# A change to a kernel

A Trainium2 kernel in raw Bass. Each change is traced through the code before it is run; then its result is given, and at the end why.

## The inputs

From the reference program:

~~~python
kernel_name = 'mk_cond_resid_d2_seqx_r2_6278c0'
_drawn_inputs = setup_inputs
def setup_inputs(seed: int=0):
    np.random.seed(seed)
    _w = jnp.asarray
    def _rec_inputs():
        import jax
        import jax.numpy as jnp
        _rk = jax.random.key(seed)
        x = -7.109e-05 + 0.9999 * jax.random.normal(jax.random.fold_in(_rk, 1), (32, 128, 2048), jnp.float32)
        _lenS = 128 - jax.random.randint(jax.random.fold_in(_rk, 7), (32,), 0, max(1, 128 // 4) + 1, jnp.int32)
        _lenS2 = 128 - jax.random.randint(jax.random.fold_in(_rk, 8), (32,), 0, max(1, 128 // 4) + 1, jnp.int32)
        itok_B_0_15 = jax.random.randint(jax.random.fold_in(_rk, 11), (32,), 0, 16, jnp.int32)
        itok_B_3_7 = jax.random.randint(jax.random.fold_in(_rk, 12), (32,), 3, 8, jnp.int32)
        return (x, itok_B_0_15, itok_B_3_7)
    x, itok_B_0_15, itok_B_3_7 = _rec_inputs()
    def _L0_cond_setup():
        import jax, jax.numpy as jnp
        import numpy as np
        B, C, T = (64, 128, 2048)
        S, D = (16, 128)
        key = jax.random.key(seed)
        k1, k2, k3 = jax.random.split(key, 3)
        x = jax.random.normal(k1, (B, C, T), dtype=jnp.float32)
        condition = jax.random.randint(k2, (B,), 0, S, dtype=jnp.int64)
        bound = float(np.sqrt(6.0 / C))
        weights = jax.random.uniform(k3, (S, C, D), dtype=jnp.float32, minval=-bound, maxval=bound)
        return {'x': x, 'condition': condition, 'weights': weights}
    _L0_cond_all = _L0_cond_setup()
    _L0_cond_in = {k: v for k, v in _L0_cond_all.items() if k in ('weights',)}
    del _L0_cond_all
    def _L1_cond_setup():
        import jax, jax.numpy as jnp
        import numpy as np
        MAX_LORAS, OUT, IN = (8, 2048, 2048)
        B, S = (4, 1024)
        key = jax.random.key(seed)
        k1, k2, k3 = jax.random.split(key, 3)
        x = jax.random.normal(k1, (B, S, IN), dtype=jnp.float32)
        weight = jax.random.normal(k2, (MAX_LORAS, OUT, IN), dtype=jnp.float32) * 0.02
        adapter_ids = jax.random.randint(k3, (B,), 0, MAX_LORAS, dtype=jnp.int32)
        return {'x': x, 'weight': weight, 'adapter_ids': adapter_ids}
    _L1_cond_all = _L1_cond_setup()
    _L1_cond_in = {k: v for k, v in _L1_cond_all.items() if k in ('weight',)}
    del _L1_cond_all
    return {'x': x, 'itok_B_0_15': itok_B_0_15, 'itok_B_3_7': itok_B_3_7, 'L0_cond_weights': _L0_cond_in['weights'], 'L1_cond_weight': _L1_cond_in['weight']}
def setup_inputs(seed=0):
    import zlib
    import numpy as np
    out = dict(_drawn_inputs(seed))
    spreads = {}
    factors = {}
    for name, (base, spread) in spreads.items():
        noise = np.random.default_rng([zlib.crc32(name.encode()), seed]).standard_normal(out[name].shape)
        drawn = base * np.exp(spread * noise) if base else spread * noise
        out[name] = jnp.asarray(drawn.astype(out[name].dtype))
    for name, factor in factors.items():
        out[name] = (out[name] * factor).astype(out[name].dtype)
    return out
~~~

## The kernel

This version passes the check below. Lines that stand in the diff are not repeated here, as marked.

~~~python
from contextlib import ExitStack
import concourse.bass as bass
from concourse import mybir
F32 = mybir.dt.float32
F32R = mybir.dt.float32r
I32 = mybir.dt.int32
ALU = mybir.AluOpType
COPY = mybir.ActivationFunctionType.Copy
AX_X = mybir.AxisListType.X
ds = bass.ds
P = 128
B = 32
T = 2048
NC = 512
CHUNKS = T // NC
STEPS = CHUNKS * B
KB = T // P
SQ = 32
QUAD = P // SQ
PIECES = 4
# ... lines 21 to 27 stand in the diff
    ctx = ExitStack()
    with ctx:
        def sb(name, shape, dt=F32):
            return ctx.enter_context(nc.sbuf_tensor(name, shape, dt))
        def ps(name, shape):
            return ctx.enter_context(nc.psum_tensor(name, shape, F32))
        def sem(name):
            return ctx.enter_context(nc.semaphore(name))
        y_dram = nc.dram_tensor("y_scratch", (B, P, T), F32, kind="Internal").ap()
        w_high = sb("w_high", [P, 2 * WBUF], F32R)
        w_low = sb("w_low", [P, 2 * WBUF], F32R)
        w_nat = [sb(f"w_nat{s}", [P, OA * PF]) for s in range(2)]
        w_turn = sb("w_turn", [P, KP * NC])
        y_high = [sb(f"y_high{s}", [P, KB * P], F32R) for s in range(2)]
# ... lines 42 to 73 stand in the diff
        sort_mm = sem("sort_mm")
        group_tables = sem("group_tables")
# ... lines 76 to 85 stand in the diff
        y_high_made = sem("y_high_made")
        y_raw_made = sem("y_raw_made")
        y_split = sem("y_split")
        y_stored = sem("y_stored")
        gemm_done = sem("gemm_done")
# ... lines 91 to 107 stand in the diff
                    sp.wait_ge(w_turned, q * PIECES + m + 1)
                    for b in range(QUAD):
# ... lines 110 to 115 stand in the diff
            nc.gpsimd.iota(chunk_seq.rearrange("p (c b) -> p c b", b=B), [[256, CHUNKS], [1, B]], channel_multiplier=0,
                           allow_small_or_imprecise_dtypes=True).then_inc(consts_made, 1)
            nc.gpsimd.iota(counting, [[1, P]], channel_multiplier=0,
                           allow_small_or_imprecise_dtypes=True).then_inc(consts_made, 1)
            nc.gpsimd.iota(part_i[:], [[0, 1]], channel_multiplier=1).then_inc(consts_made, 1)
            pool.wait_ge(consts_made, 1)
# ... lines 122 to 230 stand in the diff
        def _(dve):
            done = [0]
            def link(instruction):
                done[0] += 1
                instruction.then_inc(sort_step, 1)
                dve.wait_ge(sort_step, done[0])
            dve.sem_inc(w_turned, 2)
            nc.vector.memset(cols[:], 0.0).then_inc(sort_step, 1)
            done[0] = 1
            dve.wait_ge(consts_made, 5)
            nc.vector.tensor_scalar(seq_i[:], part_i[:], B - 1, None, ALU.bitwise_and).then_inc(sort_step, 1)
            nc.vector.tensor_scalar(quad_i[:], part_i[:], P - B, None, ALU.bitwise_and).then_inc(sort_step, 1)
            done[0] += 2
# ... lines 244 to 348 stand in the diff
                blocks = seq[s][:].rearrange("c (m j r) -> c m r j", m=PIECES, r=KP)
                for k in range(KB):
                    last = nc.tensor.matmul(y_ps[:, k * P:(k + 1) * P], blocks[:, k // KP, k % KP, :], a0[s][:],
# ... lines 352 to 359 stand in the diff
                    if k % KP == 0:
                        pe.wait_ge(w_ready, q * PIECES + (k // KP + 1))
                    ys = y_high[s][:, k * P:(k + 1) * P]
                    nc.tensor.matmul(out_ps[s][:], ys, w_high[:, ds(at + k * NC, NC)], start=(k == 0), stop=False)
                    nc.tensor.matmul(out_ps[s][:], ys, w_low[:, ds(at + k * NC, NC)], start=False, stop=False)
                pe.wait_ge(y_split, t + 1)
                for k in range(KB):
                    ys = y_low[s][:, k * P:(k + 1) * P]
                    last = nc.tensor.matmul(out_ps[s][:], ys, w_high[:, ds(at + k * NC, NC)],
# ... lines 369 to 386 stand in the diff
    import concourse.bacc as bacc
    from concourse.bass_utils import run_bass_kernel_spmd
    nc = bacc.Bacc("TRN2", target_bir_lowering=False, num_devices=1, dynamic_dma_scratch_size=1024)
    arrays, args = {}, []
    for name in _INS:
        a = np.ascontiguousarray(inputs[name])
        arrays[f"in_{name}"] = a
        args.append(nc.dram_tensor(f"in_{name}", a.shape, mybir.dt.from_np(a.dtype), kind="ExternalInput").ap())
    args.append(nc.dram_tensor("out", (B, P, T), F32, kind="ExternalOutput").ap())
    build(nc, *args)
    r = run_bass_kernel_spmd(nc, [arrays], core_ids=[0])
    return r.results[0]["out"]
~~~

## The check

Each version is built for the chip and then run in the instruction-level simulator with its race detector on. The run must end, and the outputs must be finite and agree with the reference within bounds. A version can fail by a data race, a semaphore race, a deadlock, NaN or inf, wrong values, a read of memory that it has not written, or a refusal by the build. The simulator fills memory that was never written with NaN and refuses most reads of bytes that still belong to an earlier tile.

## Change 1, to the kernel above

~~~diff
--- before.py
+++ after.py
@@ -21,7 +21,9 @@
 KP = KB // PIECES
 PF = SQ * KP
 OA = NC // SQ
+TURN = 6
 WBUF = KB * NC
+HALF = KP * NC // 2
 MAXQ = 32
 DMA = 16
 def build(nc, x, cond, adapter, w0, w1, out):
@@ -42,32 +44,32 @@
         y_low = [sb(f"y_low{s}", [P, KB * P], F32R) for s in range(2)]
         seq = [sb(f"seq{s}", [P, T]) for s in range(2)]
         y_raw = sb("y_raw", [P, KB * P])
+        ring = [*seq, y_raw]
         a0 = [sb(f"a0_{s}", [P, P]) for s in range(2)]
         out_sb = [sb(f"out_sb{s}", [P, NC]) for s in range(2)]
         ident_zero = sb("ident_zero", [P, (2 * CHUNKS - 1) * P])
         ident = ident_zero[:, (CHUNKS - 1) * P:CHUNKS * P]
         chunk_seq, counting, key_row, not_before, at_step, own, before, before_group, hot = (
             y_raw[:, i * P:(i + 1) * P] for i in range(9))
-        at_group, past_group = hot[:, 0:MAXQ], hot[:, MAXQ:2 * MAXQ]
+        by_group = hot[:, 0:2 * MAXQ]
         part_i = sb("part_i", [P, 1], I32)
         seq_i = sb("seq_i", [P, 1], I32)
         quad_i = sb("quad_i", [P, 1], I32)
         ids_row = sb("ids_row", [P, B], I32)
         cond_i = sb("cond_i", [B, 1], I32)
         cols = sb("cols", [P, 16])
-        COL = {n: i for i, n in enumerate(
-            ["seq", "quad", "cond", "column", "key", "group_key", "rank", "start", "first", "row", "first_row",
-             "first_quad", "group", "group2", "one"])}
-        def col(name):
-            return cols[:, COL[name]:COL[name] + 1]
-        step_tab = sb("step_tab", [1, 3 * STEPS], I32)
-        group_of = sb("group_of", [1, STEPS], I32)
-        buffer_of = sb("buffer_of", [1, STEPS], I32)
-        group_tab = sb("group_tab", [1, 3 * MAXQ + 1], I32)
+        COLS = ["seq", "cond", "result", "group", "first_row", "first_eye", "one",
+                "quad", "key", "group_key", "rank", "start", "first", "row", "eye", "group2"]
+        def col(first, last=None):
+            return cols[:, COLS.index(first):COLS.index(last or first) + 1]
+        SEQ, COND, RESULT, GROUP = range(4)
+        step_tab = sb("step_tab", [4, STEPS], I32)
+        buffer_tab = sb("buffer_tab", [4, STEPS], I32)
+        ROW, EYE, FREE = range(3)
+        group_tab = sb("group_tab", [3, 2 * MAXQ + 2], I32)
         y_ps = ps("y_ps", [P, KB * P])
         out_ps = [ps(f"out_ps{s}", [P, NC]) for s in range(2)]
-        sort_ps = out_ps[1]
-        GROUP_PS, STEP_PS, OF_PS, TAB_PS = 0, 4, 4, 4
+        group_ps, group_tab_ps, step_ps = out_ps[1][:, 0:1], out_ps[1][0:3, P:P + 2 * MAXQ], out_ps[0][0:4, 0:STEPS]
         ids_loaded = sem("ids_loaded")
         consts_made = sem("consts_made")
         sort_step = sem("sort_step")
@@ -76,10 +78,12 @@
         step_tables = sem("step_tables")
         w_loaded = [sem(f"w_loaded{s}") for s in range(2)]
         w_diag = sem("w_diag")
+        w_half_turned = sem("w_half_turned")
         w_turned = sem("w_turned")
         w_rounded = sem("w_rounded")
         w_ready = sem("w_ready")
         seq_loaded = [sem(f"seq_loaded{s}") for s in range(2)]
+        y_loaded = [sem(f"y_loaded{r}") for r in range(3)]
         a_loaded = [sem(f"a_loaded{s}") for s in range(2)]
         a_ready = sem("a_ready")
         y_made = sem("y_made")
@@ -91,17 +95,20 @@
         out_free = sem("out_free")
         out_stored = [sem(f"out_stored{s}") for s in range(2)]
         block = ctx.enter_context(nc.Block())
-        def table(eng, tab, i, most, at=0):
-            return eng.value_load(tab[0:1, ds(i + at, 1)], min_val=0, max_val=most)
+        def by_step(eng, row, t, most, tab=step_tab):
+            return eng.value_load(tab[row:row + 1, ds(t, 1)], min_val=0, max_val=most)
+        def of_group(eng, row, q, most):
+            return eng.value_load(group_tab[row:row + 1, ds(q, 1)], min_val=0, max_val=most)
+        def count_groups(eng):
+            return by_step(eng, GROUP, STEPS - 1, MAXQ - 1) + 1
         @block.sync
         def _(sp):
             sp.dma_start(ids_row[:], adapter.partition_broadcast(P)).then_inc(ids_loaded, DMA)
             sp.dma_start(cond_i[:], cond.rearrange("(b o) -> b o", o=1)).then_inc(ids_loaded, DMA)
-            sp.wait_ge(step_tables, 1)
-            groups = sp.value_load(group_of[0:1, STEPS - 1:STEPS], min_val=3, max_val=MAXQ - 1) + 1
+            sp.wait_ge(group_tables, 1)
             rows = w1.rearrange("e o i -> (e o) i")
-            with sp.Fori(0, groups) as q:
-                row = table(sp, group_tab, q, rows.shape[0] - NC)
+            def load_group(q):
+                row = of_group(sp, ROW, q, rows.shape[0] - NC)
                 chunk = rows[ds(row, NC), :].rearrange("(a p) i -> p a i", p=SQ)
                 for m in range(PIECES):
                     s = m % 2
@@ -110,6 +117,10 @@
                         i0 = (m * QUAD + b) * PF
                         sp.dma_start(w_nat[s][b * SQ:(b + 1) * SQ, :].rearrange("p (a f) -> p a f", f=PF),
                                      chunk[:, :, i0:i0 + PF]).then_inc(w_loaded[s], DMA)
+            load_group(0)
+            sp.wait_ge(step_tables, 1)
+            with sp.Fori(1, count_groups(sp)) as q:
+                load_group(q)
         @block.gpsimd
         def _(pool):
             nc.gpsimd.memset(ident_zero[:], 0.0).then_inc(consts_made, 1)
@@ -122,109 +133,120 @@
             nc.gpsimd.affine_select(out=ident, in_=ident, compare_op=ALU.not_equal, fill=1.0, base=0,
                                     pattern=[[-1, P]], channel_multiplier=1).then_inc(consts_made, 1)
             pool.wait_ge(consts_made, 5)
-            def first_weights(t, s):
-                pool.wait_ge(a_loaded[s], (t - s) * (DMA // 2) + DMA)
+            def first_weights(p, s):
+                pool.wait_ge(a_loaded[s], (p + 1) * DMA)
                 nc.gpsimd.tensor_tensor(a0[s][:], a0[s][:], ident, ALU.add).then_inc(a_ready, 1)
             def low_part(t, s, raw):
                 pool.wait_ge(y_high_made, t + 1)
                 nc.gpsimd.tensor_tensor(y_low[s][:], raw, y_high[s][:], ALU.subtract).then_inc(y_split, 1)
-            def from_y_raw(t, s):
+            def low_part_0(t, s):
                 pool.wait_ge(y_raw_made, t + 1)
                 low_part(t, s, y_raw[:])
             first_weights(0, 0)
-            with pool.Fori(0, B - 2, 2) as t:
-                for s in range(2):
-                    first_weights(t + s + 1, 1 - s)
-                    from_y_raw(t + s, s)
-            first_weights(B - 1, 1)
-            from_y_raw(B - 2, 0)
-            from_y_raw(B - 1, 1)
-            with pool.Fori(B, STEPS - 1, 2) as t:
-                for s in range(2):
-                    low_part(t + s, s, seq[s][:])
+            with pool.Fori(0, B // 2 - 1) as p:
+                first_weights(p, 1)
+                low_part_0(2 * p, 0)
+                first_weights(p + 1, 0)
+                low_part_0(2 * p + 1, 1)
+            first_weights(B // 2 - 1, 1)
+            low_part_0(B - 2, 0)
+            low_part_0(B - 1, 1)
+            with pool.Fori(0, (STEPS - B) // TURN) as k:
+                for d in range(TURN):
+                    low_part(k * TURN + (B + d), d % 2, ring[d % 3][:])
         @block.scalar
         def _(act):
             act.sem_inc(out_free, 2)
-            def load_x(t, s):
-                b = table(act, step_tab, t, B - 1)
-                c = table(act, step_tab, t, w0.shape[0] - 1, STEPS)
+            def load_x(p, s):
+                b = by_step(act, SEQ, 2 * p + s, B - 1)
+                c = by_step(act, COND, 2 * p + s, w0.shape[0] - 1)
                 act.dma_start(seq[s][:], x[ds(b, 1), :, :].rearrange("o c t -> (o c) t")).then_inc(seq_loaded[s], DMA)
                 act.dma_start(a0[s][:], w0[ds(c, 1), :, :].rearrange("o c d -> (o c) d")).then_inc(a_loaded[s], DMA)
-            def load_y(t, s):
-                b = table(act, step_tab, t, B - 1)
-                act.dma_start(seq[s][:], y_dram[ds(b, 1), :, :].rearrange("o p n -> (o p) n")).then_inc(seq_loaded[s], DMA)
-            def high_part(t, s, raw, first=False):
+            def load_y(t, r):
+                b = by_step(act, SEQ, t, B - 1)
+                act.dma_start(ring[r][:], y_dram[ds(b, 1), :, :].rearrange("o p n -> (o p) n")).then_inc(y_loaded[r], DMA)
+            def take_y(t, s, first=False):
+                act.wait_ge(y_made, t + 1)
                 if not first:
                     act.wait_ge(gemm_done, t)
-                nc.scalar.activation(y_high[s][:], raw, COPY).then_inc(y_high_made, 1)
-            def take_y(t, s, first=False):
-                act.wait_ge(y_made, t + 1)
-                high_part(t, s, y_ps[:], first)
+                nc.scalar.activation(y_high[s][:], y_ps[:], COPY).then_inc(y_high_made, 1)
                 if not first:
                     act.wait_ge(y_stored, t * DMA)
                     act.wait_ge(y_split, t)
                 nc.scalar.activation(y_raw[:], y_ps[:], COPY).then_inc(y_raw_made, 1)
-                b = table(act, step_tab, t, B - 1)
+                b = by_step(act, SEQ, t, B - 1)
                 act.wait_ge(y_raw_made, t + 1)
                 act.dma_start(y_dram[ds(b, 1), :, :].rearrange("o p n -> (o p) n"), y_raw[:]).then_inc(y_stored, DMA)
-            def take_result(t, s, first=False):
-                b = table(act, step_tab, t, B - 1)
-                n0 = table(act, step_tab, t, T - NC, 2 * STEPS)
+            def take_result(p, s, first=False):
+                t = 2 * p + s
+                at = by_step(act, RESULT, t, B * P * T - NC)
                 if not first:
-                    act.wait_ge(out_stored[s], (t - s) * (DMA // 2))
+                    act.wait_ge(out_stored[s], p * DMA)
                 act.wait_ge(gemm_done, t + 2)
                 nc.scalar.activation(out_sb[s][:], out_ps[s][:], COPY).then_inc(out_free, 1)
                 act.wait_ge(out_free, t + 3)
-                act.dma_start(out[ds(b, 1), :, ds(n0, NC)].rearrange("o d n -> (o d) n"), out_sb[s][:])\
-                   .then_inc(out_stored[s], DMA)
-            def step_0(t, s, first=False):
-                act.wait_ge(y_made, t + 2)
-                load_x(t + 3, 1 - s)
-                take_y(t + 1, 1 - s)
-                take_result(t, s, first)
-            def step_n(t, s, load=True):
-                act.wait_ge(seq_loaded[1 - s], (t + s) * (DMA // 2) + DMA)
-                high_part(t + 1, 1 - s, seq[1 - s][:])
-                if load:
-                    act.wait_ge(y_split, t + 2)
-                    load_y(t + 3, 1 - s)
-                take_result(t, s)
+                act.dma_start(bass.AP(out.tensor, at, [[T, P], [1, NC]]), out_sb[s][:]).then_inc(out_stored[s], DMA)
             act.wait_ge(step_tables, 1)
             load_x(0, 0)
+            act.wait_ge(w_loaded[0], QUAD * DMA)
+            load_x(0, 1)
+            for m in range(PIECES):
+                for h in range(2):
+                    if h == 0:
+                        act.wait_ge(w_half_turned, m + 1)
+                    else:
+                        act.wait_ge(w_turned, m + 3)
+                    at = m * KP * NC + h * HALF
+                    nc.scalar.activation(w_high[:, at:at + HALF], w_turn[:, h * HALF:(h + 1) * HALF], COPY)\
+                        .then_inc(w_rounded, 1)
+                if m == 0:
+                    act.wait_ge(y_made, 1)
+                    load_x(1, 0)
+                    take_y(0, 0, first=True)
+            act.wait_ge(y_made, 2)
             load_x(1, 1)
-            act.wait_ge(y_made, 1)
+            take_y(1, 1)
+            take_result(0, 0, first=True)
+            act.wait_ge(y_made, 3)
             load_x(2, 0)
-            take_y(0, 0, first=True)
-            step_0(0, 0, first=True)
-            step_0(1, 1, first=True)
-            with act.Fori(2, B - 4, 2) as t:
-                step_0(t, 0)
-                step_0(t + 1, 1)
-            step_0(B - 4, 0)
+            take_y(2, 0)
+            take_result(0, 1, first=True)
+            with act.Fori(1, B // 2 - 2) as p:
+                act.wait_ge(y_made, 2 * p + 2)
+                load_x(p + 1, 1)
+                take_y(2 * p + 1, 1)
+                take_result(p, 0)
+                act.wait_ge(y_made, 2 * p + 3)
+                load_x(p + 2, 0)
+                take_y(2 * p + 2, 0)
+                take_result(p, 1)
+            p = B // 2 - 2
+            act.wait_ge(y_made, B - 2)
+            load_x(p + 1, 1)
+            take_y(B - 3, 1)
+            take_result(p, 0)
             for t in (B - 3, B - 2):
                 act.wait_ge(y_made, t + 2)
-                load_y(t + 3, 1 - t % 2)
-                take_y(t + 1, 1 - t % 2)
-                take_result(t, t % 2)
+                load_y(t + 3, (t + 3) % B)
+                take_y(t + 1, (t + 1) % 2)
+                take_result(t // 2, t % 2)
             act.wait_ge(y_stored, B * DMA)
-            with act.Fori(B - 1, STEPS - 4, 2) as t:
-                act_t = t
-                act.wait_ge(seq_loaded[0], (act_t + 1) * (DMA // 2) + DMA)
-                high_part(act_t + 1, 0, seq[0][:])
-                act.wait_ge(y_split, act_t + 2)
-                load_y(act_t + 3, 0)
-                take_result(act_t, 1)
-                act_t = t + 1
-                act.wait_ge(seq_loaded[1], (act_t) * (DMA // 2) + DMA)
-                high_part(act_t + 1, 1, seq[1][:])
-                act.wait_ge(y_split, act_t + 2)
-                load_y(act_t + 3, 1)
-                take_result(act_t, 0)
-            for t in (STEPS - 3, STEPS - 2):
-                act.wait_ge(seq_loaded[1 - t % 2], (t + 1) // 2 * DMA + DMA)
-                high_part(t + 1, 1 - t % 2, seq[1 - t % 2][:])
-                take_result(t, t % 2)
-            take_result(STEPS - 1, 1)
+            def later_step(k, d, load=True):
+                t = k * TURN + (B + d)
+                act.wait_ge(y_loaded[d % 3], (k * (TURN // 3) + (d // 3 + 1)) * DMA)
+                act.wait_ge(gemm_done, t)
+                nc.scalar.activation(y_high[d % 2][:], ring[d % 3][:], COPY).then_inc(y_high_made, 1)
+                if load:
+                    act.wait_ge(y_split, t)
+                    load_y(t + 2, (d + 2) % 3)
+                take_result(k * (TURN // 2) + (B + d - 1) // 2, (d + 1) % 2)
+            turns = (STEPS - B) // TURN
+            with act.Fori(0, turns - 1) as k:
+                for d in range(TURN):
+                    later_step(k, d)
+            for d in range(TURN):
+                later_step(turns - 1, d, load=d < TURN - 2)
+            take_result(STEPS // 2 - 1, 1)
             for s in range(2):
                 act.wait_ge(out_stored[s], STEPS // 2 * DMA)
         @block.vector
@@ -244,105 +266,116 @@
             dve.wait_ge(sort_step, done[0])
             nc.vector.tensor_copy(col("seq"), seq_i[:]).then_inc(sort_step, 1)
             nc.vector.tensor_copy(col("quad"), quad_i[:]).then_inc(sort_step, 1)
-            nc.vector.tensor_scalar(col("column"), quad_i[:], NC // B, None, ALU.mult).then_inc(sort_step, 1)
+            nc.vector.tensor_scalar(col("eye"), quad_i[:], -float(P // B), float((CHUNKS - 1) * P), ALU.mult,
+                                    ALU.add).then_inc(sort_step, 1)
+            nc.vector.tensor_scalar(col("result"), quad_i[:], float(NC // B), None, ALU.mult).then_inc(sort_step, 1)
             nc.vector.memset(col("one"), 1.0).then_inc(sort_step, 1)
-            done[0] += 4
+            done[0] += 5
+            dve.wait_ge(sort_step, done[0])
+            link(nc.vector.scalar_tensor_tensor(out=col("result"), in0=col("seq"), scalar=float(P * T),
+                                                in1=col("result"), op0=ALU.mult, op1=ALU.add))
             dve.wait_ge(ids_loaded, 2 * DMA)
             link(nc.vector.scalar_tensor_tensor(
                 out=key_row.rearrange("p (c b) -> p c b", b=B),
                 in0=ids_row[:].unsqueeze(1).to_broadcast([P, CHUNKS, B]), scalar=float(B),
                 in1=chunk_seq.rearrange("p (c b) -> p c b", b=B), op0=ALU.mult, op1=ALU.add))
-            nc.vector.tensor_copy(col("cond")[0:B, :], cond_i[:]).then_inc(sort_step, 1)
-            done[0] += 1
             link(nc.vector.tensor_tensor(own, key_row, ident, ALU.mult))
             link(nc.vector.reduce_sum(col("key"), own, AX_X))
-            link(nc.vector.tensor_tensor(col("group_key"), col("key"), col("seq"), ALU.subtract))
             nc.vector.tensor_scalar(before, key_row, col("key"), None, ALU.is_lt).then_inc(sort_step, 1)
+            nc.vector.tensor_tensor(col("group_key"), col("key"), col("seq"), ALU.subtract).then_inc(sort_step, 1)
+            nc.vector.tensor_scalar(not_before, key_row, col("key"), None, ALU.is_ge).then_inc(sort_step, 1)
+            done[0] += 3
+            dve.wait_ge(sort_step, done[0])
             nc.vector.tensor_scalar(before_group, key_row, col("group_key"), None, ALU.is_lt).then_inc(sort_step, 1)
+            nc.vector.reduce_sum(col("rank"), before, AX_X).then_inc(sort_step, 1)
             done[0] += 2
-            link(nc.vector.tensor_scalar(not_before, key_row, col("key"), None, ALU.is_ge))
-            nc.vector.reduce_sum(col("rank"), before, AX_X).then_inc(sort_step, 1)
-            done[0] += 1
+            dve.wait_ge(sort_step, done[0])
             link(nc.vector.reduce_sum(col("start"), before_group, AX_X))
-            nc.vector.tensor_tensor(col("first"), col("rank"), col("start"), ALU.is_equal).then_inc(sort_step, 1)
-            done[0] += 1
-            link(nc.vector.tensor_scalar(at_step, counting, col("rank"), None, ALU.is_equal))
-            assert done[0] == SORTED
-            link(nc.vector.tensor_scalar(col("row"), col("quad"), float(NC // B - T // B * 256 // B), None, ALU.mult))
+            link(nc.vector.tensor_tensor(col("first"), col("rank"), col("start"), ALU.is_equal))
+            assert done[0] == RANKED
+            nc.vector.tensor_scalar(at_step, counting, col("rank"), None, ALU.is_equal).then_inc(sort_step, 1)
+            nc.vector.tensor_copy(col("cond")[0:B, :], cond_i[:]).then_inc(sort_step, 1)
+            nc.vector.tensor_scalar(col("row"), col("quad"), -float(T // B * 256 // B - NC // B), None,
+                                    ALU.mult).then_inc(sort_step, 1)
+            nc.vector.tensor_tensor(col("first_eye"), col("eye"), col("first"), ALU.mult).then_inc(sort_step, 1)
+            done[0] += 4
+            dve.wait_ge(sort_step, done[0])
             link(nc.vector.scalar_tensor_tensor(out=col("row"), in0=col("group_key"), scalar=float(T // B),
                                                 in1=col("row"), op0=ALU.mult, op1=ALU.add))
             nc.vector.tensor_tensor(col("first_row"), col("row"), col("first"), ALU.mult).then_inc(sort_step, 1)
-            nc.vector.tensor_tensor(col("first_quad"), col("quad"), col("first"), ALU.mult).then_inc(sort_step, 1)
-            done[0] += 2
             dve.wait_ge(sort_mm, 1)
-            nc.vector.tensor_scalar(col("group"), sort_ps[:, 0:1], -1.0, None, ALU.add).then_inc(sort_step, 1)
-            done[0] += 1
-            link(nc.vector.tensor_scalar(col("group2"), sort_ps[:, 0:1], 1.0, None, ALU.add))
-            nc.vector.tensor_scalar(at_group, counting[:, 0:MAXQ], col("group"), None, ALU.is_equal).then_inc(sort_step, 1)
-            nc.vector.tensor_scalar(past_group, counting[:, 0:MAXQ], col("group2"), None, ALU.is_ge).then_inc(sort_step, 1)
+            nc.vector.tensor_scalar(col("group"), group_ps, -1.0, None, ALU.add).then_inc(sort_step, 1)
+            nc.vector.tensor_scalar(col("group2"), group_ps, 1.0, None, ALU.add).then_inc(sort_step, 1)
+            done[0] += 3
+            dve.wait_ge(sort_step, done[0])
+            nc.vector.tensor_scalar(by_group[:, 0:MAXQ], counting[:, 0:MAXQ], col("group"), None,
+                                    ALU.is_equal).then_inc(sort_step, 1)
+            nc.vector.tensor_scalar(by_group[:, MAXQ:], counting[:, 0:MAXQ], col("group2"), None,
+                                    ALU.is_ge).then_inc(sort_step, 1)
             done[0] += 2
             assert done[0] == GROUPED
             dve.wait_ge(sort_mm, 2)
-            o = 4
-            link(nc.vector.tensor_copy(group_of[:], sort_ps[0:1, o:o + STEPS]))
-            o += STEPS
-            nc.vector.tensor_copy(group_tab[:, 0:MAXQ], sort_ps[0:1, o:o + MAXQ]).then_inc(sort_step, 1)
-            nc.vector.tensor_scalar(group_tab[:, MAXQ:2 * MAXQ], sort_ps[0:1, o + MAXQ:o + 2 * MAXQ], -float(P // SQ),
-                                    float((CHUNKS - 1) * P), ALU.mult, ALU.add).then_inc(sort_step, 1)
-            nc.vector.tensor_scalar(group_tab[:, 2 * MAXQ:3 * MAXQ], sort_ps[0:1, o + 2 * MAXQ:o + 3 * MAXQ], 1.0, None,
-                                    ALU.add).then_inc(sort_step, 1)
-            nc.vector.tensor_scalar(buffer_of[:], group_of[:], 1, WBUF.bit_length() - 1, ALU.bitwise_and,
-                                    ALU.logical_shift_left).then_inc(sort_step, 1)
-            nc.vector.tensor_copy(step_tab[:], y_ps[0:1, 0:3 * STEPS]).then_inc(sort_step, 1)
-            done[0] += 5
-            dve.wait_ge(sort_step, done[0])
-            dve.sem_inc(step_tables, 1)
-            groups = dve.value_load(group_of[0:1, STEPS - 1:STEPS], min_val=3, max_val=MAXQ - 1) + 1
-            with dve.Fori(0, groups, 2) as q2:
-                eyes = [table(dve, group_tab, q2 + buf, (CHUNKS - 1) * P, MAXQ) for buf in range(2)]
-                frees = [dve.value_load(group_tab[0:1, ds(q2 + buf + 2 * MAXQ, 1)], min_val=1, max_val=STEPS + 1)
-                         for buf in range(2)]
+            nc.vector.tensor_copy(group_tab[:, 0:2 * MAXQ], group_tab_ps).then_inc(group_tables, 1)
+            dve.wait_ge(sort_mm, 3)
+            link(nc.vector.tensor_copy(step_tab[:], step_ps))
+            nc.vector.tensor_scalar(buffer_tab[:], step_tab[:], 1, WBUF.bit_length() - 1, ALU.bitwise_and,
+                                    ALU.logical_shift_left).then_inc(step_tables, 1)
+            def add_identity(q, m, eye):
+                s = m % 2
+                dve.wait_ge(w_loaded[s], (q * 2 + m // 2 + 1) * (QUAD * DMA))
+                squares = bass.AP(w_nat[s], 0, [[OA * PF, P], [KP * PF, QUAD], [PF + SQ, KP], [1, SQ]])
+                one = ident_zero[:, ds(eye + m * P, P)]
+                one = one.rearrange("p (b c) -> p b c", c=SQ).unsqueeze(2).to_broadcast([P, QUAD, KP, SQ])
+                nc.vector.tensor_tensor(squares, squares, one, ALU.add).then_inc(w_diag, 1)
+                dve.wait_ge(w_diag, q * PIECES + m + 1)
+            def turn(m, r0, r1):
+                nat = w_nat[m % 2][:].rearrange("p (a c r) -> p r a c", r=KP, c=SQ)
+                turned = w_turn[:].rearrange("p (r a c) -> p r a c", r=KP, c=SQ)
+                return nc.vector.transpose(turned[:, r0:r1], nat[:, r0:r1])
+            eye = of_group(dve, EYE, 0, (CHUNKS - 1) * P)
+            for m in range(PIECES):
+                add_identity(0, m, eye)
+                turn(m, 0, KP // 2).then_inc(w_half_turned, 1)
+                turn(m, KP // 2, KP).then_inc(w_turned, 1)
+                for h in range(2):
+                    at = m * KP * NC + h * HALF
+                    dve.wait_ge(w_rounded, 2 * m + h + 1)
+                    last = nc.vector.tensor_tensor(w_low[:, at:at + HALF], w_turn[:, h * HALF:(h + 1) * HALF],
+                                                   w_high[:, at:at + HALF], ALU.subtract)
+                last.then_inc(w_ready, 1)
+                dve.wait_ge(w_ready, m + 1)
+            def prepare(q, buf, eye):
+                for m in range(PIECES):
+                    n = q * PIECES + m
+                    at = buf * WBUF + m * KP * NC
+                    high = w_high[:, at:at + KP * NC]
+                    low = w_low[:, at:at + KP * NC]
+                    add_identity(q, m, eye)
+                    turn(m, 0, KP).then_inc(w_turned, 1)
+                    dve.wait_ge(w_turned, n + 3)
+                    nc.vector.tensor_copy(high, w_turn[:]).then_inc(w_rounded, 1)
+                    dve.wait_ge(w_rounded, n + PIECES + 1)
+                    nc.vector.tensor_tensor(low, w_turn[:], high, ALU.subtract).then_inc(w_ready, 1)
+                    dve.wait_ge(w_ready, n + 1)
+            prepare(1, 1, of_group(dve, EYE, 1, (CHUNKS - 1) * P))
+            with dve.Fori(2, count_groups(dve), 2) as q:
+                eyes = [of_group(dve, EYE, q + buf, (CHUNKS - 1) * P) for buf in range(2)]
+                frees = [of_group(dve, FREE, q + (MAXQ + buf), STEPS) for buf in range(2)]
                 for buf in range(2):
-                    q, eye = q2 + buf, eyes[buf]
-                    dve.wait_ge(gemm_done, frees[buf])
-                    for m in range(PIECES):
-                        s = m % 2
-                        n = q * PIECES + m
-                        nat = w_nat[s][:].rearrange("p (a c r) -> p r a c", r=KP, c=SQ)
-                        turned = w_turn[:].rearrange("p (r a c) -> p r a c", r=KP, c=SQ)
-                        at = buf * WBUF + m * KP * NC
-                        high = w_high[:, at:at + KP * NC]
-                        low = w_low[:, at:at + KP * NC]
-                        dve.wait_ge(w_loaded[s], (q * 2 + m // 2 + 1) * (QUAD * DMA))
-                        squares = bass.AP(w_nat[s], 0, [[OA * PF, P], [KP * PF, QUAD], [PF + SQ, KP], [1, SQ]])
-                        one = ident_zero[:, ds(eye + m * P, P)]
-                        one = one.rearrange("p (b c) -> p b c", c=SQ).unsqueeze(2).to_broadcast([P, QUAD, KP, SQ])
-                        nc.vector.tensor_tensor(squares, squares, one, ALU.add).then_inc(w_diag, 1)
-                        dve.wait_ge(w_diag, n + 1)
-                        nc.vector.transpose(turned, nat).then_inc(w_turned, 1)
-                        dve.wait_ge(w_turned, n + 3)
-                        nc.vector.tensor_copy(high, w_turn[:]).then_inc(w_rounded, 1)
-                        dve.wait_ge(w_rounded, n + 1)
-                        nc.vector.tensor_tensor(low, w_turn[:], high, ALU.subtract).then_inc(w_ready, 1)
-                        dve.wait_ge(w_ready, n + 1)
+                    dve.wait_ge(gemm_done, frees[buf] + 1)
+                    prepare(q + buf, buf, eyes[buf])
         @block.tensor
         def _(pe):
             pe.sem_inc(gemm_done, 1)
-            pe.wait_ge(sort_step, SORTED)
-            nc.tensor.matmul(sort_ps[:, 0:1], not_before, col("first"), start=True, stop=True).then_inc(sort_mm, 1)
-            for i, name in enumerate(["seq", "cond", "column"]):
-                nc.tensor.matmul(y_ps[0:1, i * STEPS:(i + 1) * STEPS], col(name), at_step, start=True, stop=True)
+            pe.wait_ge(sort_step, RANKED)
+            nc.tensor.matmul(group_ps, not_before, col("first"), start=True, stop=True).then_inc(sort_mm, 1)
             pe.wait_ge(sort_step, GROUPED)
-            o = 4
-            nc.tensor.matmul(sort_ps[0:1, o:o + STEPS], col("group"), at_step, start=True, stop=True)
-            o += STEPS
-            for name, taken in (("first_row", at_group), ("first_quad", at_group), ("one", past_group)):
-                last = nc.tensor.matmul(sort_ps[0:1, o:o + MAXQ], col(name), taken, start=True, stop=True)
-                o += MAXQ
-            last.then_inc(sort_mm, 1)
+            nc.tensor.matmul(group_tab_ps, col("first_row", "one"), by_group, start=True, stop=True).then_inc(sort_mm, 1)
+            nc.tensor.matmul(step_ps, col("seq", "group"), at_step, start=True, stop=True).then_inc(sort_mm, 1)
             pe.wait_ge(step_tables, 1)
-            def first_layer(t, s, first=False):
-                pe.wait_ge(seq_loaded[s], (t - s) * (DMA // 2) + DMA)
+            def first_layer(p, s, first=False):
+                t = 2 * p + s
+                pe.wait_ge(seq_loaded[s], (p + 1) * DMA)
                 pe.wait_ge(a_ready, t + 1)
                 if not first:
                     pe.wait_ge(y_raw_made, t)
@@ -352,8 +385,8 @@
                                             start=True, stop=True)
                 last.then_inc(y_made, 1)
             def gemm(t, s):
-                q = table(pe, group_of, t, MAXQ - 1)
-                at = table(pe, buffer_of, t, WBUF)
+                q = by_step(pe, GROUP, t, MAXQ - 1)
+                at = by_step(pe, GROUP, t, WBUF, buffer_tab)
                 pe.wait_ge(y_high_made, t + 1)
                 pe.wait_ge(out_free, t + 1)
                 for k in range(KB):
@@ -369,18 +402,19 @@
                                             start=False, stop=(k == KB - 1))
                 last.then_inc(gemm_done, 1)
             first_layer(0, 0, first=True)
-            with pe.Fori(0, B - 2, 2) as t:
-                for s in range(2):
-                    first_layer(t + s + 1, 1 - s)
-                    gemm(t + s, s)
-            first_layer(B - 1, 1)
+            with pe.Fori(0, B // 2 - 1) as p:
+                first_layer(p, 1)
+                gemm(2 * p, 0)
+                first_layer(p + 1, 0)
+                gemm(2 * p + 1, 1)
+            first_layer(B // 2 - 1, 1)
             gemm(B - 2, 0)
             gemm(B - 1, 1)
-            with pe.Fori(B, STEPS - 1, 2) as t:
-                for s in range(2):
-                    gemm(t + s, s)
-SORTED = 19
-GROUPED = 27
+            with pe.Fori(B // 2, STEPS // 2) as p:
+                gemm(2 * p, 0)
+                gemm(2 * p + 1, 1)
+RANKED = 19
+GROUPED = 29
 _INS = ["x", "itok_B_0_15", "itok_B_3_7", "L0_cond_weights", "L1_cond_weight"]
 def kernel(**inputs):
     import numpy as np
~~~

### Trace

1. Hunks in order.
- Constants: `TURN = 6`, `HALF = KP * NC // 2` = 1024.
- Buffers: `ring = [*seq, y_raw]`; `COLS` reordered; tables become [4,128] and `group_tab` [3,66]; sort results move to `out_ps[1][:,0:1]`, `out_ps[1][0:3,128:192]`, `out_ps[0][0:4,0:128]`.
- New semaphores `w_half_turned`, `y_loaded[0..2]`.
- `by_step` and `of_group` read table rows; SP loads group 0 after `group_tables`, the rest in `Fori(1, count_groups)`.
- Pool: pair loops; later steps read `ring[d % 3]`.
- ACT: rounds group 0 into `w_high`; three-slot y ring; output through a flat AP.
- DVE: sort rewritten; groups 0 and 1 peeled off, loop from 2.
- PE: three sort matmuls, pair loops, `RANKED = 19`, `GROUPED = 29`.

2. Do the asserts hold? Start 1, +2 = 3, +5 = 8, result link 9, key_row 10, own 11, key 12, +3 = 15, +2 = 17, start 18, first 19 = RANKED. Then +4 = 23, row link 24, +3 = 27, +2 = 29 = GROUPED. Both agree.

3. Sort values. `COLS` has 16 names for `cols` [128,16]. `col("seq","group")` is columns 0..3, matching SEQ, COND, RESULT, GROUP; `col("first_row","one")` is 4..6, matching ROW, EYE, FREE. result = seq*262144 + quad*16, maximum 31*262144+1536, below 2^24 and below the bound 8388096. eye = 384 - 4*quad, the old formula applied before the matmul. The `row` scalar is -(512-16) = -496, equal to the old value. FREE in columns 32..63 counts steps with group2 <= j, and `frees + 1` restores the old +1. `cond` rows 32..127 hold the memset zero.

4. Sort PSUM. `group_ps` is read by DVE inside counts 25..27; PE writes `group_tab_ps` in the same bank only after `pe.wait_ge(sort_step, GROUPED)`. The `step_ps` matmul goes to `out_ps[0]`, a different tensor, while DVE copies `group_tab_ps`. The first gemm writes follow `pe.wait_ge(step_tables, 1)`, whose increment comes after both PSUM copies in the DVE's in-order queue, with a `link` wait between. No bank is shared at once.

5. Table reads. `value_load` on partitions 1..3 is new; the Trainium skill does not say whether a register load may start there. `group_tab[:, 64:66]` is never written. Is it read? FREE index is q+32+buf. Adapter ids lie in 3..7, so at most 5*4 = 20 groups: last q = 18, index 51. With an odd count (impossible at 4 times the adapters present) nothing changes in range. DVE's own `of_group(dve, EYE, 0, ...)` reads `group_tab` with no printed DVE wait on `group_tables`; `link` on the `step_tab` copy waits for a later instruction of the same engine. The PSUM page of the Trainium skill states the VectorE queue is strict FIFO, and the intervening completed op covers the write. `count_groups(dve)` reads `step_tab`, covered directly by that link. `buffer_tab` is read by PE after `step_tables`.

6. Group 0 on DVE and ACT. `w_turned` starts at 2. Piece m: `w_half_turned` reaches m+1, `w_turned` m+3; ACT waits exactly these. Layout of `w_turn` is (r a c) with 512 per r, so r 0..1 is bytes of elements 0..1023 = the first HALF. ACT increments `w_rounded` to 2m+h+1, which DVE waits for. Next `turn` overwrites `w_turn` after `dve.wait_ge(w_ready, m + 1)`, which follows both ACT reads. Group 0 leaves `w_rounded` = 8; for q=1, m=0, n=4 the wait is n+PIECES+1 = 9. Agrees. SP's printed `w_turned >= q*4+m+1` means piece n-2 is turned, both halves in order.

7. Can ACT's inserted work at m = 0 block? `act.wait_ge(w_loaded[0], 64)`: value 128 needs piece 2, which needs `w_turned` 3 and does not depend on ACT, but its issue follows DVE's wait at 64, so 64 is a true stage. `y_made >= 1` needs `seq_loaded[0]` 16 and `a_ready` 1, both from `load_x(0,0)`. `take_y(0,0)` waits only on its own `y_raw_made`. PE then does `first_layer(0,1)`, then `gemm(0)` waiting `w_ready` 1..4, which ACT's m = 1..3 supply without waiting on any gemm. No cycle.

8. First phase. `load_x(1,0)` after `y_made` 1; `load_x(1,1)` after 2; loop p=1: y_made 4, loads step 5, takes y 3, result 2; y_made 5, loads step 6. Last trip p=13 loads steps 29 and 30 and takes results 26, 27. Then p=14: `y_made >= 30`, loads step 31 into slot 1 (last read by step 29), takes y 29, result 28. Pool and PE waits (p+1)*16 match the load counts.

9. Transition. t=29: `(t+3) % B` = 0, loads step 32 into `ring[0]` after `y_made` 31 (step 30 done with `seq[0]`). t=30: index 1, after `y_made` 32. Step 32 uses d=0, ring 0; step 33 ring 1. Are their `y_dram` rows stored? Steps 32, 33 share the sequences of the lowest adapter in chunk 0, so steps 0 and 1; `take_y(29)` waited `y_stored >= 29*16`, and each store is issued only after the previous completes. Covered.

10. Later steps. k=0,d=0, t=32: waits `y_loaded[0]` 16, `gemm_done` 32 (gemm 30 finished with `y_high[0]`). Then `y_split >= 32` (Pool's step 31 finished reading `y_raw`) and `y_stored >= 512` earlier, before `load_y(34, 2)` overwrites `y_raw`; the sort temporaries in it are long dead. d=1: `y_split >= 33` frees ring 0 for step 35; d=3 waits `y_loaded[0]` 32, the second load. k=1,d=0 waits 48: loads 32, 35, 38. One load per slot is in flight, since the next is issued after ACT's own wait. Results: d=0 gives (31//2=15, 1) = step 31; d=1 gives (16,0) = 32; k=15,d=5 gives 45+18 = 63, s=0, step 126; then 127. Loads stop at t=125 loading 127.

11. Pool reads `ring[d % 3]` after `y_high_made >= t+1`, which ACT raises after its `y_loaded` wait, so the load is ordered through ACT. Writing `y_low[s]` at t is behind `gemm_done >= t`, the same chain. 16 trips of 6 cover 32..127. For a deadlock: ACT at t waits `y_split` t (step t-1, needs `y_high_made` t) and `gemm_done` t+1 (gemm t-1, needs `out_free` t, reached by result t-3). All are earlier events.

12. Weights: DVE loop q=2 waits `gemm_done >= count(groups <= 0)+1`, so buffer 0 is free; ACT's writes to it finished before `w_ready` 4. Output AP `[[T,P],[1,NC]]` at the result offset addresses `out[b, :, n0:n0+512]`. SBUF growth is under 2 KiB, and the table rows shrink per partition; three semaphores are added.

13. Weighing. No count, index or wait shows a certain fault. The riskiest new access is `load_y(t + 2, 2)` into `y_raw`, closed by `act.wait_ge(y_split, t)` and `act.wait_ge(y_stored, B * DMA)`. Remaining doubt: DVE's register read of `group_tab` without its own semaphore wait, register loads from partitions above 0, and register use in the six-step loops. The forecast is a pass.

Verdict before the run: it passes the check (chance of passing: 66 in 100).

### Result

The version passed the check.

## Why change 1 passed

A near version failed with a data race:

~~~text
PsumBankConflict: PSUM bank conflict (core 0): DVE READ(out_ps1) and the earlier PE WRITE(out_ps1) both use PSUM bank 5, partitions 0-31, and nothing orders them: the earlier instruction is PE instruction #3 and engine DVE is only synchronized with PE instructions through #2.
Prior Instruction I-1981 :  PE Matmult out=[dt.float32@out_ps1_set+128:[[512, 4], [1, 128]]] in=[dt.float32@y_raw_set+512:[[2048, 128], [1, 128]], dt.float32@cols_set:[[16, 128], [1, 4]]] start_tensor_calc=True stop_tensor_calc=True tile_size=(128, 32) tile_position=(0, 0)  update:S[sort_mm]++1
[cut]
~~~

From that version to this one:

~~~diff
--- before.py
+++ after.py
@@ -70,5 +70,5 @@
         y_ps = ps("y_ps", [P, KB * P])
         out_ps = [ps(f"out_ps{s}", [P, NC]) for s in range(2)]
-        group_ps, step_ps, group_tab_ps = out_ps[1][:, 0:1], out_ps[1][0:4, P:2 * P], out_ps[1][0:3, 2 * P:2 * P + 2 * MAXQ]
+        group_ps, group_tab_ps, step_ps = out_ps[1][:, 0:1], out_ps[1][0:3, P:P + 2 * MAXQ], out_ps[0][0:4, 0:STEPS]
         ids_loaded = sem("ids_loaded")
         consts_made = sem("consts_made")
~~~

The weakest place is the end of the sort. PE issues the `group_tab_ps` and `step_ps` matmuls back to back, raising `sort_mm` to 2 and 3. DVE copies `group_tab_ps` after `dve.wait_ge(sort_mm, 2)`, so that copy can overlap the third matmul.

The rule comes from the Trainium skill, "PSUM — Partial Sum Buffer": two engines may not touch one bank and 32-partition quadrant at once, even at different columns. The message applies the same rule.

In the near version `step_ps` was `out_ps[1][0:4, P:2 * P]`. I-1981 writes `out_ps1_set+128:[[512, 4], [1, 128]]`, which is that slice, as PE instruction #3, while DVE is synchronized only through #2. The DVE instruction is cut from the message; it is likely the `group_tab_ps` copy, columns 256..319 against the matmul's 128..255. The columns are disjoint but share bank 5, partitions 0-31.

The same matmuls, waits and copy stand in the passing version. What protects them is `out_ps[0][0:4, 0:STEPS]`: another tensor of 512 fp32, one full bank, likely bank 4 after the four banks of `y_ps`. DVE reads it only after `dve.wait_ge(sort_mm, 3)`. Inside `out_ps[1]`, `pe.wait_ge(sort_step, GROUPED)` keeps the second matmul behind the `group_ps` reads. Behaviour on the chip: not run.

The trace in hindsight. Step 4 decided it: it put the `step_ps` matmul in another tensor while DVE copies `group_tab_ps`. Step 13 ranked the `y_raw` reload as riskiest; the near run failed on the sort bank instead.

Step 7 is false in "waits only on its own `y_raw_made`": `take_y` also waits `y_made >= 1`, already met there. It is also loose on `w_ready`: ACT's m = 1..3 lead to values 2 to 4, and value 1 comes from its m = 0 halves, already rounded by then. Step 12 is false in "three semaphores are added": there are four, `w_half_turned` and three `y_loaded`. Its "SBUF growth" is misleading too: nothing grows, as the tables fall from 2,948 to 1,288 bytes per partition.

Step 5 rested on inference for DVE's `group_tab` load, covered only through a later instruction's `link`, and left open `value_load` from partitions above 0. The build and simulator accepted both, and the six-step loops; the chip was not run.

To carry over. When a change splits one completion increment into one per matmul so that a reader can start early, list the matmuls still in flight at each wait value and check that none writes the reader's PSUM bank and quadrant. Disjoint columns do not separate them.
